# Two-layer graph message passing over 200000 edges with per-node normalisation

A Trainium2 kernel in raw Bass, and a series of changes to it. Each change is traced through the code, then its result is given.

The kernel projects the 49 blocks of node rows in `X` through `XT` into the DRAM tables `tabP` and `tabQ`, in 13 chunks. The tensor engine multiplies into banks 4 and 5, a second engine copies each result into a `PT` slot, and the sync engine stores that slot, with `s_tab` holding back the reuse of a slot. The function `edges` walks 391 groups of 512 edges: indirect DMAs gather `tabQ` rows into ten `Q` slots, windows of `tabP` go to `PB`, and the tensor engine sums the rectified messages per node window, which the vector engine adds into `AC`. A flag read at run time chooses between this path and a general one that accumulates into `sumD`. The function `update` then normalises the node rows, and counted semaphores order work between the engines.

## The inputs

The reference program's inputs, by name, type and shape:

~~~text
x: float32 [6250, 128]
src: int32 [200000]
dst: int32 [200000]
edge_attr_128: float32 [200000, 128]
L0_gnn_u: float32 [64, 128]
L0_gnn_W1: float32 [128, 512]
L0_gnn_b1: float32 [128]
L0_gnn_W2: float32 [128, 384]
L0_gnn_b2: float32 [128]
L1_gnn_msg_w1: float32 [384, 128]
L1_gnn_msg_b1: float32 [128]
L1_gnn_msg_w2: float32 [128, 128]
L1_gnn_msg_b2: float32 [128]
L1_gnn_upd_w1: float32 [256, 128]
L1_gnn_upd_b1: float32 [128]
L1_gnn_upd_w2: float32 [128, 128]
L1_gnn_upd_b2: float32 [128]
~~~

## The kernel

This version passes the check below. Parts that the changes do not touch are left out, as marked.

~~~python
import concourse.bass as bass
from concourse import mybir
from contextlib import ExitStack
F32 = mybir.dt.float32
BF16 = mybir.dt.bfloat16
I32 = mybir.dt.int32
ALU = mybir.AluOpType
ACT = mybir.ActivationFunctionType
AX = mybir.AxisListType.X
N = 6250
E = 200000
D = 128
P = 128
J = 4
GE = P * J
NG = -(-E // GE)
GFULL = E // GE
OVER = NG * GE - E
LAST = E - GE
W = 64
NB = -(-N // P)
NP = NB * P
NT = NP + P
TRASH = NT
NA = NT + P
VOID = NP + 7
NBT = N - (NB - 1) * P
EPS = 1e-5
CH = [(b, min(4, NB - b)) for b in range(0, NB, 4)]
NC = len(CH)
GB = [(b * P, min(P, NG - b * P)) for b in range(-(-NG // P))]
R_EA, R_PB, R_BC, R_Q, R_ST, R_S, R_M = 6, 4, 2, 10, 3, 6, 3
PF = R_Q - 2
def build(nc, a, out):
    ctx = ExitStack()
    with ctx:
        def sb(name, shape, dt=F32):
            return ctx.enter_context(nc.sbuf_tensor(name, shape, dt))
        def sem(name):
            return ctx.enter_context(nc.semaphore(name))
        def sems(name, n):
            return [sem(f"{name}{i}") for i in range(n)]
        tabP = [nc.dram_tensor(f"tabP{l}", [NT, D], F32) for l in range(2)]
        tabQ = [nc.dram_tensor(f"tabQ{l}", [NT, D], F32) for l in range(2)]
        relD = nc.dram_tensor("relD", [NG, GE], BF16)
        sumD = [nc.dram_tensor(f"sumD{l}", [NA, D + 1], F32) for l in range(2)]
        bank = [ctx.enter_context(nc.psum_tensor(f"bank{i}", [P, 512], F32)) for i in range(8)]
# ... lines 48 to 69 left out
        Q = Qr[:, :].rearrange("p (r j d) -> p r j d", r=R_Q, j=J)
        X = sb("X", [P, NB, D])
        XT = sb("XT", [P, NP])
        AC = sb("AC", [P, 2, NT])
# ... lines 74 to 83 left out
        BIG = sb("BIG", [P, 12160])
        def carve(at, shape, dt=F32):
            n = 1
            for s in shape:
                n *= s
            w = n * (2 if dt == BF16 else 4) // 4
            v = BIG[:, at:at + w]
            if dt != F32:
                v = v.bitcast(dt)
            if len(shape) == 2:
                v = v.rearrange("p (a b) -> p a b", b=shape[1])
            if len(shape) == 3:
                v = v.rearrange("p (a b c) -> p a b c", b=shape[1], c=shape[2])
            return v, at + w
# ... lines 98 to 102 left out
        w1, at = carve(at, [4, D])
        w2, at = carve(at, [3, D])
        mwT, at = carve(at, [D])
        w1d, at = carve(at, [D])
        k3, at = carve(at, [3, 5, D], BF16)
        k3f, at = carve(at, [4, D])
        PT, at = carve(12160 - 8 * D, [2, 4 * D])
        es = []
        for l in range(2):
            v = {n: sems(f"{n}{l}_", r) for n, r in (("ea", R_EA), ("pb", R_PB), ("bc", R_BC), ("q", R_Q))}
            v.update((n, sem(f"{n}{l}")) for n in ("T", "cp", "C", "st", "s", "tt", "rl", "A", "ag", "gg", "gsc"))
            es.append(v)
        gs = [{"ea": v["ea"][0], "all": v["ea"][1], "g": v["gg"], "sc": v["gsc"],
               "ct": v["pb"][0], "bt": v["pb"][1], "bv": v["pb"][2], "idx": v["bc"][0], "v": v["bc"][1],
               "T": v["T"], "c": v["cp"], "C": v["C"], "d": v["st"], "dT": v["s"], "h": v["tt"],
               "G": v["rl"], "Gs": v["A"], "done": v["ag"], "own": v["pb"][3]} for v in es]
        s_fl = [sem(f"s_fl{l}") for l in range(2)]
        s_tab = [[sems(f"s_tab{l}{t}_", 2) for t in range(2)] for l in range(2)]
        def table_products(e, c, l, t, ready, freed):
            b, n = CH[c]
            if c >= 2:
                e.wait_ge(freed, c - 1)
            for k in range(n):
                last = e.matmul(bank[4 + c % 2][:, k * D:(k + 1) * D], XT[:, (b + k) * P:(b + k + 1) * P],
                                wab[l][:, t * D:(t + 1) * D], start=True, stop=True)
            last.then_inc(ready, 1)
        def table_copy(e, c, l, t, ready, freed):
            n = CH[c][1]
            e.wait_ge(ready, c + 1)
            if c >= 2:
                e.wait_ge(s_tab[l][t][c % 2], 16 * (c // 2))
            o, i = PT[:, c % 2, 0:n * D], bank[4 + c % 2][:, 0:n * D]
            (e.copy if e is nc.scalar else e.tensor_copy)(o, i).then_inc(freed, 1)
        def table_store(e, c, l, t, freed):
            b, n = CH[c]
            e.wait_ge(freed, c + 1)
            tab = (tabP, tabQ)[t][l]
            e.dma_start(tab[b * P:(b + n) * P, :].rearrange("(b p) d -> p b d", p=P),
                        PT[:, c % 2, 0:n * D].rearrange("p (b d) -> p b d", d=D)).then_inc(s_tab[l][t][c % 2], 16)
        def table_stored(e, l, t):
            for h in range(2):
                e.wait_ge(s_tab[l][t][h], 16 * len(range(h, NC, 2)))
        def gathers(e, l, g0, g1):
            for g in range(g0, g1):
                if g >= R_Q:
                    e.wait_ge(es[l]["tt"], g - R_Q + 1)
                for j in range(J):
                    e.indirect_dma_start(Q[:, g % R_Q, j, :], None, tabQ[l][:, :],
                                         bass.IndirectOffsetOnAxis(ap=srcE[:, g, j:j + 1], axis=0)).then_inc(es[l]["q"][g % R_Q], 16)
        def edge_rows(e, t, v, s):
            e.dma_start(t[:, 0:3, :], v[0:3 * P * GE].rearrange("(b g e) -> g b e", b=3, e=GE)).then_inc(s, 16)
            m = GFULL - 3 * P
            e.dma_start(t[0:m, 3, :], v[3 * P * GE:GFULL * GE].rearrange("(g e) -> g e", e=GE)).then_inc(s, 16)
            e.dma_start(t[m:m + 1, 3, :], v[LAST:E].rearrange("(g e) -> g e", e=GE)).then_inc(s, 16)
        def by_tile(t):
            return t.rearrange("g b (j p) -> g b j p", p=P)
        def by_edge(t):
            return t.rearrange("g b (p j) -> g b j p", j=J)
        SPAN = [(P, b) for b in range(3)] + [(NG - 3 * P, 3)]
        def number_transposes(e, fr, gb, q):
            g0, n = GB[gb]
            for j in range(J):
                last = e.transpose(bank[q][:, j * P:j * P + n], fr[0:n, gb, j * P:(j + 1) * P], ident[0:n, 0:n])
            return last
        def number_copy(e, to, gb, q):
            g0, n = GB[gb]
            return e.tensor_copy(to[:, g0:g0 + n, :].rearrange("p g j -> p j g"),
                                 bank[q][:, :].rearrange("p (j g) -> p j g", j=J)[:, :, 0:n])
        s_ed, s_w, s_id, s_idn, s_cst, s_sr, s_st, s_se, s_wt, s_wc, s_xt, s_xc, s_xz, s_q, s_qv, s_zero, s_row, s_z, s_u2 = (
            sem(n) for n in ("s_ed", "s_w", "s_id", "s_idn", "s_cst", "s_sr", "s_st", "s_se", "s_wt", "s_wc", "s_xt",
                             "s_xc", "s_xz", "s_q", "s_qv", "s_zero", "s_row", "s_z", "s_u2"))
        s_xs = sems("s_xs", 4)
        XCH = [(0, 16), (16, 32), (32, NB - 1)]
        with nc.Block() as block:
            @block.sync
            def _(e):
                e.dma_start(w1.rearrange("p a d -> p (a d)"), a["L0_gnn_W1"]).then_inc(s_w, 16)
                for i, (b0, b1) in enumerate(XCH):
                    e.dma_start(X[:, b0:b1, :], a["x"][b0 * P:b1 * P, :].rearrange("(b p) d -> p b d", p=P)).then_inc(s_xs[i], 16)
                    if b0 == 0:
                        edge_rows(e, sR, a["src"], s_ed)
                e.wait_ge(s_xz, 1)
                e.dma_start(X[0:NBT, NB - 1, :], a["x"][(NB - 1) * P:N, :]).then_inc(s_xs[3], 16)
                edge_rows(e, dR, a["dst"], s_row)
                for c in range(NC):
                    table_store(e, c, 0, 1, s_qv)
                table_stored(e, 0, 1)
                e.wait_ge(s_row, 16 * (3 + 12))
                e.wait_ge(s_z, 16 * 6)
            @block.scalar
            def _(e):
                e.dma_start(w2.rearrange("p a d -> p (a d)"), a["L0_gnn_W2"]).then_inc(s_row, 16)
                for r, n in enumerate(("L0_gnn_b1", "L0_gnn_b2", "L1_gnn_msg_b1", "L1_gnn_msg_b2", "L1_gnn_upd_b2")):
                    e.dma_start(rows[0:1, r, :], a[n].rearrange("(a d) -> a d", a=1)).then_inc(s_row, 16)
                e.dma_start(ucol[:, :], a["L0_gnn_u"][0, :].rearrange("(d a) -> d a", a=1)).then_inc(s_row, 16)
                e.dma_start(ub1c[:, :], a["L1_gnn_upd_b1"].rearrange("(d a) -> d a", a=1)).then_inc(s_row, 16)
                e.dma_start(mw1[:, :, :], a["L1_gnn_msg_w1"].rearrange("(a p) d -> p a d", p=P)).then_inc(s_row, 16)
                e.dma_start(mw2[:, 0:D], a["L1_gnn_msg_w2"]).then_inc(s_row, 16)
                e.dma_start(mw2[:, D:D + 1], a["L1_gnn_msg_b2"].rearrange("(d a) -> d a", a=1)).then_inc(s_row, 16)
                e.dma_start(uw1[:, :, :], a["L1_gnn_upd_w1"].rearrange("(a p) d -> p a d", p=P)).then_inc(s_row, 16)
                e.wait_ge(s_zero, 1)
                for t in (*tabP, *tabQ):
                    e.dma_start(t[NP:NT, :], zero[:, 0:D]).then_inc(s_z, 16)
                for t in sumD:
                    e.dma_start(t.rearrange("(b p) d -> p b d", p=P), zero[:, :].unsqueeze(1).broadcast_to([P, NA // P, D + 1])).then_inc(s_z, 16)
                for c, (b, n) in enumerate(CH):
                    e.wait_ge(s_xt, c + 1)
                    e.copy(XT[:, b * P:(b + n) * P], bank[2 + c % 2][:, 0:n * P]).then_inc(s_xc, 1)
            @block.gpsimd
            def _(e):
                e.memset(ident[:, :], 0.0).then_inc(s_id, 1)
                e.wait_ge(s_id, 1)
                e.affine_select(out=ident[:, :], in_=ident[:, :], compare_op=ALU.not_equal, fill=1.0, base=0,
                                pattern=[[-1, P]], channel_multiplier=1).then_inc(s_idn, 1)
                e.memset(zero[:, :], 0.0).then_inc(s_zero, 1)
                e.memset(ones[:, :], 1.0).then_inc(s_cst, 1)
                e.memset(onesb[:, :], 1.0).then_inc(s_cst, 1)
                e.memset(low[:, :], 1.0).then_inc(s_id, 1)
                e.iota(iotaf[:, :], pattern=[[1, W]], base=0, channel_multiplier=0,
                       allow_small_or_imprecise_dtypes=True).then_inc(s_cst, 1)
                e.iota(iotap[:, :], pattern=[[1, 1]], base=0, channel_multiplier=1,
                       allow_small_or_imprecise_dtypes=True).then_inc(s_cst, 1)
                e.iota(startI[:, :], pattern=[[GE, NG]], base=0, channel_multiplier=0).then_inc(s_id, 1)
                e.wait_ge(s_id, 3)
                e.affine_select(out=low[:, :], in_=low[:, :], compare_op=ALU.is_gt, fill=0.0, base=0,
                                pattern=[[-1, P]], channel_multiplier=1).then_inc(s_cst, 1)
                e.memset(startI[0:1, NG - 1:NG], LAST).then_inc(s_cst, 1)
                e.dma_start(uw2[:, :], a["L1_gnn_upd_w2"]).then_inc(s_u2, 16)
                e.wait_ge(s_u2, 16)
            @block.vector
            def _(e):
                e.memset(X[96:P, NB - 1, :], 0.0).then_inc(s_xz, 1)
                e.memset(stat[:, :], 0.0).then_inc(s_xz, 1)
                e.wait_ge(s_wt, 1)
                e.tensor_copy(wab[0][:, 0:2 * D], bank[6][:, 0:2 * D])
                e.tensor_copy(wc[0][:, :], bank[6][:, 2 * D:3 * D])
                e.tensor_copy(w1d[:, :], bank[6][:, 3 * D:4 * D]).then_inc(s_wc, 1)
                e.wait_ge(s_ed, 48)
                for r, b in SPAN:
                    e.tensor_copy(by_tile(srcR)[0:r, b], by_edge(sR)[0:r, b]).then_inc(s_sr, 1)
                for gb in range(len(GB)):
                    e.wait_ge(s_st, gb + 1)
                    number_copy(e, srcE, gb, gb % 2).then_inc(s_se, 1)
                for c in range(NC):
                    table_copy(e, c, 0, 1, s_q, s_qv)
                e.memset(AC[:, :, :], 0.0).then_inc(s_xz, 1)
            @block.tensor
            def _(e):
                e.wait_ge(s_idn, 1)
                e.wait_ge(s_w, 16)
                for k in range(4):
                    last = e.transpose(bank[6][:, k * D:(k + 1) * D], w1[:, k, :], ident[:, :])
                last.then_inc(s_wt, 1)
                def xt(c):
                    b, n = CH[c]
                    for i, (b0, b1) in enumerate(XCH + [(NB - 1, NB)]):
                        if b0 < b + n and b < b1:
                            e.wait_ge(s_xs[i], 16)
                    if c >= 2:
                        e.wait_ge(s_xc, c - 1)
                    for k in range(n):
                        last = e.transpose(bank[2 + c % 2][:, k * P:(k + 1) * P], X[:, b + k, :], ident[:, :])
                    last.then_inc(s_xt, 1)
                xt(0)
                xt(1)
                for gb in range(len(GB)):
                    e.wait_ge(s_sr, gb + 1)
                    if gb >= 2:
                        e.wait_ge(s_se, gb - 1)
                    number_transposes(e, srcR, gb, gb % 2).then_inc(s_st, 1)
                e.wait_ge(s_wc, 1)
                for c in range(NC):
                    e.wait_ge(s_xc, c + 1)
                    table_products(e, c, 0, 1, s_q, s_qv)
                    if c + 2 < NC:
                        xt(c + 2)
        s_v, s_relv, s_mask, s_et, s_ee, s_rd, s_w2, s_w3, s_c0, s_c1, s_c2, s_vt, s_p, s_pv, s_k, s_kd = (
            sem(n) for n in ("s_v", "s_relv", "s_mask", "s_et", "s_ee", "s_rd", "s_w2", "s_w3", "s_c0", "s_c1", "s_c2",
                             "s_vt", "s_p", "s_pv", "s_k", "s_kd"))
        with nc.Block(no_gpsimd_drain=True) as block:
            @block.gpsimd
            def _(e):
                e.wait_ge(s_relv, 1)
                m = NG - 3 * P
                for t, v in ((relR, -1.0), (relB, -1.0), (absR, float(VOID))):
                    w = t[0:m, 3, :].rearrange("g (j p) -> g j p", p=P)[:, :, 0:OVER // J]
                    last = e.affine_select(out=w, in_=w, compare_op=ALU.not_equal, fill=v, base=-(m - 1),
                                           pattern=[[0, J], [0, OVER // J]], channel_multiplier=1)
                last.then_inc(s_mask, 1)
                gathers(e, 0, 0, PF)
            @block.vector
            def _(e):
                cnt = [0]
                def link(ins):
                    ins.then_inc(s_v, 1)
                    cnt[0] += 1
                    e.wait_ge(s_v, cnt[0])
# ... lines 300 to 302 left out
                for r, b in SPAN:
                    e.tensor_scalar(by_tile(relR)[0:r, b], by_edge(dR)[0:r, b], basF[0:r, b:b + 1], None, ALU.subtract)
                    e.tensor_scalar(by_tile(relB)[0:r, b], by_edge(dR)[0:r, b], basF[0:r, b:b + 1], None, ALU.subtract)
                    last = e.tensor_copy(by_tile(absR)[0:r, b], by_edge(dR)[0:r, b])
# ... lines 307 to 312 left out
                link(e.tensor_scalar(vio[:, 4:8], stat[:, 4:8], 0.0, None, ALU.is_lt))
                e.tensor_reduce(vsum[:, :], vio[:, :], AX, ALU.add).then_inc(s_relv, 1)
                e.tensor_copy(wab[1][:, 0:D], mw1[:, 1, :])
                e.tensor_copy(wab[1][:, D:2 * D], mw1[:, 0, :])
# ... lines 317 to 348 left out
            def _(e):
                for c in range(NC):
                    table_copy(e, c, 0, 0, s_p, s_pv)
            @block.tensor
            def _(e):
                for k in range(3):
                    e.transpose(bank[7][:, k * D:(k + 1) * D], w2[:, k, :], ident[:, :])
                e.transpose(bank[7][:, 3 * D:4 * D], mw2[:, 0:D], ident[:, :]).then_inc(s_w2, 1)
                for c in range(3):
                    table_products(e, c, 0, 0, s_p, s_pv)
                e.wait_ge(s_w3, 1)
                e.matmul(bank[6][0:1, 0:D], ucol[:, :], w1d[:, :], start=True, stop=True)
                e.matmul(bank[6][0:1, D:2 * D], ucol[:, :], w2T[:, 2, :], start=True, stop=True)
                e.matmul(bank[6][0:1, 2 * D:3 * D], mw2[:, D:D + 1], uw1[:, 1, :], start=True, stop=True)
                e.matmul(bank[6][:, 3 * D:4 * D], mwT[:, :], uw1[:, 1, :], start=True, stop=True).then_inc(s_c0, 1)
                e.wait_ge(s_c1, 1)
                e.matmul(bank[3][:, :], ones[0:1, :], crow[0:1, :, :].rearrange("p a d -> p (a d)"), start=True, stop=True).then_inc(s_c2, 1)
                for gb, (g0, n) in enumerate(GB):
                    e.transpose(bank[2][0:1, gb * P:gb * P + n], basF[0:n, gb:gb + 1], ident[0:n, 0:n])
                e.wait_ge(s_relv, 1)
                e.matmul(bank[7][0:1, 0:1], ones[:, 0:1], vsum[:, :], start=True, stop=True).then_inc(s_vt, 1)
                e.wait_ge(s_mask, 1)
                for i, fr in enumerate((relR, absR)):
                    for gb in range(len(GB)):
                        q = i * len(GB) + gb
                        if q >= 2:
                            e.wait_ge(s_ee, q - 1)
                        number_transposes(e, fr, gb, q % 2).then_inc(s_et, 1)
                for c in range(3, NC):
                    table_products(e, c, 0, 0, s_p, s_pv)
            @block.sync
            def _(e):
                for c in range(3):
                    table_store(e, c, 0, 0, s_pv)
                e.wait_ge(s_mask, 1)
                e.dma_start(relD[0:3 * P, :].rearrange("(b g) e -> g b e", g=P), relB[:, 0:3, :]).then_inc(s_rd, 16)
                e.dma_start(relD[3 * P:NG, :], relB[0:NG - 3 * P, 3, :]).then_inc(s_rd, 16)
                e.wait_ge(s_k, 2)
                for h in range(3):
                    e.dma_start(K3[h:h + 1, :], k3[0:1, h, :, :].rearrange("p a d -> p (a d)")).then_inc(s_kd, 16)
                for c in range(3, NC):
                    table_store(e, c, 0, 0, s_pv)
                table_stored(e, 0, 0)
                e.wait_ge(s_rd, 32)
                e.wait_ge(s_kd, 48)
        at = 0
        g_ea, at = carve(at, [J, D])
        g_P, at = carve(at, [D])
# ... lines 397 to 407 left out
        g_iC, at = carve(at, [1], I32)
        g_all, at = carve(at, [NB, D + 1])
        g_ct, at = carve(at, [2, P])
        def hold(e, l, s, value):
            e.wait_ge(s, value)
            e.sem_inc(gs[l]["own"], 1)
        def general_sync(e, l):
            q = gs[l]
            with e.Fori(0, NG) as i:
                hold(e, l, q["T"], i * J + 1)
                first = e.value_load(startI[0:1, bass.ds(i, 1)], min_val=0, max_val=LAST)
                e.dma_start(g_ea.rearrange("p j d -> p (j d)"),
                            a["edge_attr_128"][bass.ds(first, GE), :].rearrange("(p j) d -> p (j d)", j=J)).then_inc(q["ea"], 16)
            e.wait_ge(q["done"], NG * J + 1)
            e.dma_start(g_all, sumD[l][0:NP, :].rearrange("(b p) d -> p b d", p=P)).then_inc(q["all"], 16)
        def general_gpsimd(e, l):
            q = gs[l]
            for r in range(PF):
                e.wait_ge(es[l]["q"][r], 16 * J)
            e.sem_inc(q["done"], 1)
            with e.Fori(0, NG) as i:
                hold(e, l, q["idx"], i + 1)
                for j in range(J):
                    hold(e, l, q["h"], i * J + (j + 1))
                    for tab, to, ix in ((tabP, g_P, g_iD), (tabQ, g_Q, g_iS)):
                        e.indirect_dma_start(to, None, tab[l][:, :],
                                             bass.IndirectOffsetOnAxis(ap=ix[:, j:j + 1], axis=0)).then_inc(q["g"], 16)
                    hold(e, l, q["Gs"], i * J + (j + 1))
                    e.indirect_dma_start(sumD[l][:, :], bass.IndirectOffsetOnAxis(ap=g_iC[:, 0:1], axis=0), g_G, None,
                                         compute_op=ALU.add, bounds_check=NA - 1).then_inc(q["sc"], 16)
                    e.wait_ge(q["sc"], i * (16 * J) + 16 * (j + 1))
                    e.sem_inc(q["done"], 1)
        def general_scalar(e, l):
# ... lines 441 to 445 left out
        def general_tensor(e, l):
            q = gs[l]
            e.sem_inc(q["T"], 1)
            with e.Fori(0, NG) as i:
                e.wait_ge(q["ea"], i * 16 + 16)
                for j in range(J):
                    e.wait_ge(q["h"], i * J + (j + 1))
# ... lines 453 to 465 left out
        def general_vector(e, l):
# ... lines 467 to 470 left out
            with e.Fori(0, NG) as i:
# ... lines 472 to 475 left out
                for j in range(J):
# ... lines 477 to 481 left out
                    e.wait_ge(q["done"], i * J + (j + 1))
                    e.tensor_copy(g_d, g_iD[:, j:j + 1].broadcast_to([P, P])).then_inc(q["d"], 1)
                    e.wait_ge(q["dT"], i * J + (j + 1))
                    link(e.tensor_scalar(g_e, bank[2][:, 0:P], g_d[:, 0:1], None, ALU.is_equal))
# ... lines 486 to 488 left out
                    link(e.tensor_tensor(g_k[:, 3:4], g_k[:, 2:3], g_k[:, 1:2], ALU.mult))
                    link(e.tensor_tensor(g_iC, g_k[:, 3:4], g_d[:, 0:1], ALU.add))
                    e.wait_ge(q["C"], i * J + (j + 1))
                    e.wait_ge(q["g"], i * (32 * J) + 32 * (j + 1))
                    link(e.tensor_tensor(g_u, bank[1][:, 0:D], g_P, ALU.add))
                    link(e.tensor_tensor(g_u, g_u, g_Q, ALU.add))
                    link(e.tensor_tensor(g_u, g_u, cb[:, l, :], ALU.add))
                    e.tensor_scalar(g_h[:, 0:D], g_u, 0.0, None, ALU.max).then_inc(q["h"], 1)
                    e.wait_ge(q["G"], i * J + (j + 1))
                    e.tensor_copy(g_G, bank[3][:, 0:D + 1]).then_inc(q["Gs"], 1)
            e.wait_ge(q["all"], 16)
            t = 2 - l
            for b in range(NB):
                if b >= 2:
                    e.wait_ge(q["bt"], b - 1)
                e.tensor_copy(g_ct[:, b % 2, :], g_all[:, b, D:D + 1].broadcast_to([P, P])).then_inc(q["ct"], 1)
                if b:
                    e.wait_ge(q["bt"], b)
                    e.tensor_copy(AC[:, 0:t, (b - 1) * P:b * P], bank[(b - 1) % 2][:, 0:t * P].rearrange("p (t n) -> p t n", n=P)).then_inc(q["bv"], 1)
            e.wait_ge(q["bt"], NB)
            e.tensor_copy(AC[:, 0:t, (NB - 1) * P:NP], bank[(NB - 1) % 2][:, 0:t * P].rearrange("p (t n) -> p t n", n=P)).then_inc(q["bv"], 1)
        def edges(l):
            at = 0
# ... lines 512 to 524 left out
            def start(g):
                return g * GE if g < GFULL else LAST
            ctl = 2 if l == 0 else 1
            with nc.Block() as block:
                @block.sync
                def _(e):
                    ok = e.value_load(flagI[0:1, 0:1], min_val=0, max_val=1)
                    with e.If(ok):
                        for g in range(NG):
                            if g >= R_EA:
                                e.wait_ge(v_T, g - R_EA + 1)
                            e.dma_start(ea[:, g % R_EA, :], eav[start(g):start(g) + GE, :].rearrange("(p j) d -> p (j d)", j=J)).then_inc(v_ea[g % R_EA], 16)
                            if g % 4 == 0:
                                k = g // 4
                                n = min(4, NG - g)
                                if k >= R_BC:
                                    e.wait_ge(v_st, 4 * (k - R_BC) + 4)
                                e.dma_start(bc[0:W, k % R_BC, 0:n * GE], relD[g:g + n, :].rearrange("g e -> (g e)").unsqueeze(0).broadcast_to([W, n * GE])).then_inc(v_bc[k % R_BC], 16)
                            if g >= R_PB:
                                e.wait_ge(v_C, g - R_PB + 1)
                            base = e.value_load(baseI[0:1, g:g + 1], min_val=0, max_val=N - 1)
                            e.dma_start(PB[0:W, g % R_PB, :], tabP[l][bass.ds(base, W), :]).then_inc(v_pb[g % R_PB], 16)
                    with e.Else():
                        general_sync(e, l)
                @block.gpsimd
                def _(e):
                    ok = e.value_load(flagI[0:1, 0:1], min_val=0, max_val=1)
                    with e.If(ok):
                        gathers(e, l, PF, NG)
                    with e.Else():
                        general_gpsimd(e, l)
                @block.scalar
                def _(e):
                    ok = e.value_load(flagI[0:1, 0:1], min_val=0, max_val=1)
                    with e.If(ok):
                        for i in range(NG + 2):
                            if i < NG:
                                e.wait_ge(v_T, i + 1)
                                if i >= 2:
                                    e.wait_ge(v_C, i - 1)
                                e.copy(eT[:, i % 2, :], bank[i % 2][:, :]).then_inc(v_cp, 1)
                            g = i - 2
                            if g >= 0:
                                e.wait_ge(v_tt, g + 1)
                                m = M[:, g % R_M, :, :].rearrange("p j d -> p (j d)")
                                e.activation(m, m, ACT.Relu).then_inc(v_rl, 1)
                    with e.Else():
                        general_scalar(e, l)
                @block.vector
                def _(e):
                    ok = e.value_load(flagI[0:1, 0:1], min_val=0, max_val=1)
                    with e.If(ok):
                        for r in range(R_ST):
                            e.memset(ST[W:W + 1, r, :], 1.0)
                        for r in range(R_PB):
                            e.tensor_copy(PB[W:W + 1, r, :], cb[W:W + 1, l, :])
                        for i in range(NG + 3):
                            if i < NG:
                                k = i // 4
                                if i % 4 == 0:
                                    e.wait_ge(v_bc[k % R_BC], 16 * (k // R_BC + 1))
                                if i >= R_ST:
                                    e.wait_ge(v_C, i - R_ST + 1)
                                e.tensor_tensor(ST[0:W, i % R_ST, :], bank[6][0:W, W:W + 1].broadcast_to([W, GE]),
                                                bc[0:W, k % R_BC, (i % 4) * GE:(i % 4 + 1) * GE], ALU.is_equal).then_inc(v_st, 1)
                                if i >= R_S:
                                    e.wait_ge(v_A, i - R_S + 1)
                                rel = relE[:, i, :].unsqueeze(2).broadcast_to([P, J, W])
                                io = bank[6][:, 0:W].unsqueeze(1).broadcast_to([P, J, W])
                                if l == 0:
                                    e.tensor_tensor(S16[:, i % R_S, :, :], io, rel, ALU.is_equal)
                                e.tensor_tensor(S[:, i % R_S, :, :], io, rel, ALU.is_equal).then_inc(v_s, 1)
                            g = i - 1
                            if 0 <= g < NG:
                                e.wait_ge(v_C, g + 1)
                                e.wait_ge(v_q[g % R_Q], 64 * (g // R_Q + 1))
                                if g >= R_M:
                                    e.wait_ge(v_A, g - R_M + 1)
                                e.tensor_tensor(M[:, g % R_M, :, :].rearrange("p j d -> p (j d)"), bank[2 + g % 2][:, :],
                                                Q[:, g % R_Q, :, :].rearrange("p j d -> p (j d)"), ALU.add).then_inc(v_tt, 1)
                            g = i - 3
                            if g >= 0:
                                base = e.value_load(baseI[0:1, g:g + 1], min_val=0, max_val=N - 1)
                                e.wait_ge(v_A, g + 1)
                                if g:
                                    e.wait_ge(v_ag, g)
                                acc = AC[:, 0:ctl, bass.ds(base, W)]
                                e.tensor_tensor(acc, acc, bank[4 + g % 2][:, 0:ctl * W].rearrange("p (t w) -> p t w", w=W),
                                                ALU.add).then_inc(v_ag, 1)
                    with e.Else():
                        general_vector(e, l)
                @block.tensor
                def _(e):
                    ok = e.value_load(flagI[0:1, 0:1], min_val=0, max_val=1)
                    with e.If(ok):
                        for i in range(NG + 3):
                            if i < NG:
                                e.wait_ge(v_ea[i % R_EA], 16 * (i // R_EA + 1))
                                if i >= 2:
                                    e.wait_ge(v_cp, i - 1)
                                for j in range(J):
                                    last = e.transpose(bank[i % 2][:, j * P:(j + 1) * P], ea[:, i % R_EA, j * D:(j + 1) * D], ident[:, :])
                                last.then_inc(v_T, 1)
                            g = i - 1
                            if 0 <= g < NG:
                                e.wait_ge(v_cp, g + 1)
                                e.wait_ge(v_st, g + 1)
                                e.wait_ge(v_pb[g % R_PB], 16 * (g // R_PB + 1))
                                if g >= 2:
                                    e.wait_ge(v_tt, g - 1)
                                for j in range(J):
                                    c = bank[2 + g % 2][:, j * D:(j + 1) * D]
                                    e.matmul(c, eT[:, g % 2, j * P:(j + 1) * P], wc[l][:, :], start=True, stop=False)
                                    last = e.matmul(c, ST[0:W + 1, g % R_ST, j * P:(j + 1) * P], PB[0:W + 1, g % R_PB, :], start=False, stop=True)
                                last.then_inc(v_C, 1)
                            g = i - 3
                            if g >= 0:
                                e.wait_ge(v_rl, g + 1)
                                e.wait_ge(v_s, g + 1)
                                if g >= 2:
                                    e.wait_ge(v_ag, g - 1)
                                for j in range(J):
                                    last = e.matmul(bank[4 + g % 2][:, 0:W], M[:, g % R_M, j, :], S[:, g % R_S, j, :], start=(j == 0), stop=(j == J - 1))
                                if l == 0:
                                    for j in range(J):
                                        last = e.matmul(bank[4 + g % 2][:, W:2 * W], onesb[:, :], S16[:, g % R_S, j, :], start=(j == 0), stop=(j == J - 1))
                                last.then_inc(v_A, 1)
                    with e.Else():
                        general_tensor(e, l)
# ... lines 654 to 665 left out
        def update(l):
# ... lines 667 to 675 left out
            with nc.Block() as block:
# ... lines 677 to 697 left out
                    def q1(c):
                        e.wait_ge(x_tc, c + 1)
                        table_products(e, c, 1, 1, x_q, x_qv)
# ... lines 701 to 724 left out
                def _(e):
                    cnt = [0]
                    def link(ins):
                        ins.then_inc(x_v, 1)
                        cnt[0] += 1
                        e.wait_ge(x_v, cnt[0])
                    def mean(c):
                        w, b = CH[c][1] * P, CH[c][0] * P
                        if c >= 2:
                            e.wait_ge(x_u, c - 1)
                        e.tensor_tensor(SnT[:, c % 2, 0:w], AC[:, 0, b:b + w], AC[:, 1, b:b + w], ALU.mult).then_inc(x_s, 1)
                    def first(c):
                        b, n = CH[c]
                        h = c % 3
                        e.wait_ge(x_y, c + 1)
                        if c >= 3:
                            e.wait_ge(x_n, c - 2)
                        ps = bank[c % 2][:, 0:n * D].rearrange("p (b d) -> p b d", d=D)
                        if l == 0:
                            ins = e.scalar_tensor_tensor(out=Y[:, h, 0:n, :], in0=ps, scalar=0.0, in1=X[:, b:b + n, :],
                                                         op0=ALU.max, op1=ALU.add)
                        else:
                            ins = e.tensor_tensor(Y[:, h, 0:n, :], ps, X[:, b:b + n, :], ALU.add)
                        ins.then_inc(x_f, 1)
                        e.wait_ge(x_f, c + 1)
                        for k in range(n):
                            last = e.bn_stats(st6[:, h, k, :], Y[:, h, k, :])
                        link(last)
                        for k in range(n):
                            last = e.bn_aggr(mv[:, h, k, :], st6[:, h, k, :])
                        link(last)
                        e.tensor_scalar(rs[:, h, 0:n], mv[:, h, 0:n, 1], EPS, None, ALU.add).then_inc(x_var, 1)
                    def second(c):
                        n, h = CH[c][1], c % 3
                        e.wait_ge(x_sd, c + 1)
                        link(e.reciprocal(sd[:, h, 0:n], rs[:, h, 0:n]))
                        e.scalar_tensor_tensor(out=nm[:, h, 0:n], in0=mv[:, h, 0:n, 0], scalar=-1.0, in1=sd[:, h, 0:n],
                                               op0=ALU.mult, op1=ALU.mult).then_inc(x_nm, 1)
                    if l == 0:
                        steps((0, first), (1, second))
                    else:
                        steps((0, mean), (1, first), (2, second))
                @block.scalar
                def _(e):
                    def relu(c):
                        w, h = CH[c][1] * P, c % 2
                        e.wait_ge(x_u, c + 1)
                        if c >= 2:
                            e.wait_ge(x_y, c - 1)
                        e.activation(uT[:, h, 0:w], bank[4 + h][:, 0:w], ACT.Relu, bias=ub1c[:, :]).then_inc(x_qv, 1)
                    def root(c):
                        n, h = CH[c][1], c % 3
                        e.wait_ge(x_var, c + 1)
                        e.activation(rs[:, h, 0:n], rs[:, h, 0:n], ACT.Sqrt).then_inc(x_sd, 1)
                    def norm(c):
                        b, n = CH[c]
                        h = c % 3
                        e.wait_ge(x_nm, c + 1)
                        if l == 1 and c >= 2:
                            e.wait_ge(x_o[c % 2], 16 * (c // 2))
                        to = X[:, b:b + n, :] if l == 0 else O[:, c % 2, 0:n, :]
                        for k in range(n):
                            last = e.activation(to[:, k, :], Y[:, h, k, :], ACT.Identity, bias=nm[:, h, k:k + 1], scale=sd[:, h, k:k + 1])
                        last.then_inc(x_n, 1)
                    def xt_copy(c):
                        b, n = CH[c]
                        e.wait_ge(x_t, c + 1)
                        e.copy(XT[:, b * P:(b + n) * P], bank[2 + c % 2][:, 0:n * P]).then_inc(x_tc, 1)
                    def q_copy(c):
                        table_copy(e, c, 1, 1, x_q, x_qv)
                    if l == 0:
                        steps((0, root), (1, norm), (2, xt_copy), (3, q_copy))
                    else:
                        steps((0, relu), (1, root), (2, norm))
                @block.gpsimd
                def _(e):
                    if l == 0:
                        return
                    for c, (b, n) in enumerate(CH):
                        if c >= 2:
                            e.wait_ge(x_u, c - 1)
                        e.tensor_scalar(ind[0:3, c % 2, 0:n * P], AC[0:3, 1, b * P:(b + n) * P], 1.5, None, ALU.is_lt).then_inc(x_i, 1)
                @block.sync
                def _(e):
                    if l == 0:
                        for c in range(NC):
                            table_store(e, c, 1, 1, x_qv)
                        table_stored(e, 1, 1)
                        return
                    for c, (b, n) in enumerate(CH):
                        e.wait_ge(x_n, c + 1)
                        if b + n < NB:
                            e.dma_start(out[b * P:(b + n) * P, :].rearrange("(b p) d -> p b d", p=P), O[:, c % 2, 0:n, :]).then_inc(x_o[c % 2], 16)
                        else:
                            e.dma_start(out[b * P:N, :], O[0:N - b * P, c % 2, 0, :]).then_inc(x_o[c % 2], 16)
                    for h in range(2):
                        e.wait_ge(x_o[h], 16 * len(range(h, NC, 2)))
        def between():
            b_p, b_pv, b_r = sem("b_p"), sem("b_pv"), sem("b_r")
            with nc.Block(no_gpsimd_drain=True) as block:
                @block.gpsimd
                def _(e):
                    gathers(e, 1, 0, PF)
                @block.tensor
                def _(e):
                    for c in range(NC):
                        table_products(e, c, 1, 0, b_p, b_pv)
                @block.scalar
                def _(e):
                    for c in range(NC):
                        table_copy(e, c, 1, 0, b_p, b_pv)
                @block.sync
                def _(e):
                    for c in range(NC):
                        table_store(e, c, 1, 0, b_pv)
                    table_stored(e, 1, 0)
                @block.vector
                def _(e):
                    e.tensor_scalar(AC[:, 1, :], AC[:, 1, :], 0.5, None, ALU.max).then_inc(b_r, 1)
                    e.memset(AC[:, 0, :], 0.0)
                    e.tensor_tensor(X[:, :, :], X[:, :, :], cb[:, 3:4, :].broadcast_to([P, NB, D]), ALU.add)
                    e.wait_ge(b_r, 1)
                    e.reciprocal(AC[:, 1, :], AC[:, 1, :])
        update(0)
        between()
        edges(1)
        update(1)
_INS = ["x", "src", "dst", "edge_attr_128", "L0_gnn_u", "L0_gnn_W1", "L0_gnn_b1", "L0_gnn_W2", "L0_gnn_b2",
        "L1_gnn_msg_w1", "L1_gnn_msg_b1", "L1_gnn_msg_w2", "L1_gnn_msg_b2", "L1_gnn_upd_w1", "L1_gnn_upd_b1",
        "L1_gnn_upd_w2", "L1_gnn_upd_b2"]
def kernel(**inputs):
# ... lines 856 to 861 left out
    for name in _INS:
        v = _np.ascontiguousarray(inputs[name])
        arrays[f"in_{name}"] = v
        args[name] = nc.dram_tensor(f"in_{name}", v.shape, _mybir.dt.from_np(v.dtype), kind="ExternalInput").ap()
    out = nc.dram_tensor("out_0", (N, D), _mybir.dt.float32, kind="ExternalOutput").ap()
# ... lines 867 to 870 left out
~~~

## The check

Each version is built for the chip and then run in the instruction-level simulator with its race detector on. The run must end, and the outputs must be finite and agree with the reference within bounds. A version can fail by a data race (a PSUM bank conflict among them), a semaphore race, a deadlock, NaN or inf, wrong values, a read of memory that it has not written, or a refusal by the build. The simulator fills memory that was never written with NaN and refuses most reads of bytes that still belong to an earlier tile.

## Change 1, to the kernel above

~~~diff
--- before.py
+++ after.py
@@ -168,21 +168,20 @@
             g0, n = GB[gb]
             return e.tensor_copy(to[:, g0:g0 + n, :].rearrange("p g j -> p j g"),
                                  bank[q][:, :].rearrange("p (j g) -> p j g", j=J)[:, :, 0:n])
-        s_ed, s_w, s_id, s_idn, s_cst, s_sr, s_st, s_se, s_wt, s_wc, s_xt, s_xc, s_xz, s_q, s_qv, s_zero, s_row, s_z, s_u2 = (
-            sem(n) for n in ("s_ed", "s_w", "s_id", "s_idn", "s_cst", "s_sr", "s_st", "s_se", "s_wt", "s_wc", "s_xt",
+        s_ed, s_w, s_x, s_id, s_idn, s_cst, s_sr, s_st, s_se, s_wt, s_wc, s_xt, s_xc, s_xz, s_q, s_qv, s_zero, s_row, s_z, s_u2 = (
+            sem(n) for n in ("s_ed", "s_w", "s_x", "s_id", "s_idn", "s_cst", "s_sr", "s_st", "s_se", "s_wt", "s_wc", "s_xt",
                              "s_xc", "s_xz", "s_q", "s_qv", "s_zero", "s_row", "s_z", "s_u2"))
-        s_xs = sems("s_xs", 4)
         XCH = [(0, 16), (16, 32), (32, NB - 1)]
         with nc.Block() as block:
             @block.sync
             def _(e):
                 e.dma_start(w1.rearrange("p a d -> p (a d)"), a["L0_gnn_W1"]).then_inc(s_w, 16)
-                for i, (b0, b1) in enumerate(XCH):
-                    e.dma_start(X[:, b0:b1, :], a["x"][b0 * P:b1 * P, :].rearrange("(b p) d -> p b d", p=P)).then_inc(s_xs[i], 16)
+                for b0, b1 in XCH:
+                    e.dma_start(X[:, b0:b1, :], a["x"][b0 * P:b1 * P, :].rearrange("(b p) d -> p b d", p=P)).then_inc(s_x, 16)
                     if b0 == 0:
                         edge_rows(e, sR, a["src"], s_ed)
                 e.wait_ge(s_xz, 1)
-                e.dma_start(X[0:NBT, NB - 1, :], a["x"][(NB - 1) * P:N, :]).then_inc(s_xs[3], 16)
+                e.dma_start(X[0:NBT, NB - 1, :], a["x"][(NB - 1) * P:N, :]).then_inc(s_x, 16)
                 edge_rows(e, dR, a["dst"], s_row)
                 for c in range(NC):
                     table_store(e, c, 0, 1, s_qv)
@@ -255,9 +254,8 @@
                 last.then_inc(s_wt, 1)
                 def xt(c):
                     b, n = CH[c]
-                    for i, (b0, b1) in enumerate(XCH + [(NB - 1, NB)]):
-                        if b0 < b + n and b < b1:
-                            e.wait_ge(s_xs[i], 16)
+                    last = b + n
+                    e.wait_ge(s_x, 16 * (1 if last <= 16 else 2 if last <= 32 else 3 if last < NB else 4))
                     if c >= 2:
                         e.wait_ge(s_xc, c - 1)
                     for k in range(n):
~~~

The change replaces the four semaphores `s_xs`, one per load of `X`, with a single `s_x` that `xt` waits on at cumulative counts. Two things are to be checked: whether each count of `s_x` that `xt` waits for can be reached only once the blocks of `X` it transposes have landed, and whether the thresholds 16, 32 and `NB` match the loads that cover each chunk.

Four loads on the sync queue each add 16 to `s_x`: blocks 0 to 15, 16 to 31, 32 to 47, and block 48. Between them the sync engine waits only for `e.wait_ge(s_xz, 1)`, which the vector engine's first memset meets, and never for an earlier load. All four can therefore be in flight while the tensor engine stands in `xt(0)` at `s_x >= 16`. The Trainium skill's DMA page states that a transfer runs on up to 16 engines that finish independently, that completion is not FIFO per issuing engine, and that a later transfer sharing the semaphore can fill an earlier one's count. The 16 can thus be made up by other loads, block 48's included, with blocks 0 to 3 still unwritten.

The thresholds are 16 for chunks 0 to 3, 32 for chunks 4 to 7, 48 for chunks 8 to 11 and 64 for chunk 12. They name the right number of loads. Only 64 requires all four; the smaller counts do not say which loads have landed, so the wait in `xt(0)` is a semaphore race.

Verdict: it fails with a semaphore race.

Result: the version failed with a semaphore race.

~~~text
SemaphoreRace: PE (I-228) waits for semaphore $178 s_x >= 16, which can be met by SP (I-53) (incremented it to 16) and also by SP (I-60) (incremented it to 64): on hardware the wait may pass after either.
~~~

## Change 2, to the kernel above

~~~diff
--- before.py
+++ after.py
@@ -361,6 +361,8 @@
                 e.matmul(bank[6][0:1, D:2 * D], ucol[:, :], w2T[:, 2, :], start=True, stop=True)
                 e.matmul(bank[6][0:1, 2 * D:3 * D], mw2[:, D:D + 1], uw1[:, 1, :], start=True, stop=True)
                 e.matmul(bank[6][:, 3 * D:4 * D], mwT[:, :], uw1[:, 1, :], start=True, stop=True).then_inc(s_c0, 1)
+                for c in range(3, NC):
+                    table_products(e, c, 0, 0, s_p, s_pv)
                 e.wait_ge(s_c1, 1)
                 e.matmul(bank[3][:, :], ones[0:1, :], crow[0:1, :, :].rearrange("p a d -> p (a d)"), start=True, stop=True).then_inc(s_c2, 1)
                 for gb, (g0, n) in enumerate(GB):
@@ -374,11 +376,9 @@
                         if q >= 2:
                             e.wait_ge(s_ee, q - 1)
                         number_transposes(e, fr, gb, q % 2).then_inc(s_et, 1)
-                for c in range(3, NC):
-                    table_products(e, c, 0, 0, s_p, s_pv)
             @block.sync
             def _(e):
-                for c in range(3):
+                for c in range(NC):
                     table_store(e, c, 0, 0, s_pv)
                 e.wait_ge(s_mask, 1)
                 e.dma_start(relD[0:3 * P, :].rearrange("(b g) e -> g b e", g=P), relB[:, 0:3, :]).then_inc(s_rd, 16)
~~~

The change moves the tensor engine's `table_products` for chunks 3 onward ahead of the `s_c1` wait, and widens the sync engine's first `table_store` loop to all chunks. Two things are to be checked: whether the waits on `s_p`, `s_pv` and `s_tab` can all be met in the new order, and whether every `table_store` in the sync block reads its `PT` slot while that slot holds chunk `c`.

A product of chunk c >= 2 waits for `s_pv` at c - 1. A copy waits for `s_p` at c + 1 and, from chunk 2 on, for the store two chunks back. A store waits for `s_pv` at c + 1. With products and stores both running 0 to 12, each of these waits names an earlier step, so this chain advances to chunk 12.

The sync block still holds its later loop `for c in range(3, NC):`, so chunks 3 to 12 are stored twice. Once `s_pv` has reached 13, `PT` slot 1 holds chunk 11, and the repeated store of chunk 3 puts that data in chunk 3's rows. This wrong value shows only when outputs are compared.

The race stops the run before that. Copy 12 waited for slot 0 at 96 and copy 11 for slot 1 at 80, so the first stores of chunks 0 to 10 have landed. Nothing waited for the first store of chunk 11, which brings slot 1 to 96. Its repeat writes blocks 44 to 47 of `tabP[0]` again, and the skill's DMA page says that sharing a queue does not order two DMAs.

Verdict: it fails with a data race.

Result: the version failed with a data race.

~~~text
RaceCondition: Single-core race (core 0)
WRITE(tabP0) without proper synchronization with prior op WRITE(tabP0) that updates s_tab00_1 to 96, but this WRITE only waited on s_tab00_1 >= 80. Both are SDMA packets (numbered per (queue, engine) ring, over the whole run, in the order their producers registered them): prior is packets on HWDGE queue of SP (qSPDynamicHW) engines 0,1,2,3,4,5,6,7,8,9,10,11,12,13,14,15 (#33 on engine 0); current is packets on HWDGE queue of SP (qSPDynamicHW) engines 0,1,2,3,4,5,6,7,8,9,10,11,12,13,14,15 (#48 on engine 0): same ring (engine 0), but no packet from #33 up to (not including) #48 carries DMB or WB, [cut]
[cut]
~~~

## Change 3, to the kernel above

This one passes the check and is taken as given; a later change starts from it.

~~~diff
--- before.py
+++ after.py
@@ -243,9 +243,9 @@
                 for gb in range(len(GB)):
                     e.wait_ge(s_st, gb + 1)
                     number_copy(e, srcE, gb, gb % 2).then_inc(s_se, 1)
+                e.memset(AC[:, :, :], 0.0)
                 for c in range(NC):
                     table_copy(e, c, 0, 1, s_q, s_qv)
-                e.memset(AC[:, :, :], 0.0).then_inc(s_xz, 1)
             @block.tensor
             def _(e):
                 e.wait_ge(s_idn, 1)
@@ -282,6 +282,7 @@
         with nc.Block(no_gpsimd_drain=True) as block:
             @block.gpsimd
             def _(e):
+                gathers(e, 0, 0, 4)
                 e.wait_ge(s_relv, 1)
                 m = NG - 3 * P
                 for t, v in ((relR, -1.0), (relB, -1.0), (absR, float(VOID))):
@@ -289,7 +290,7 @@
                     last = e.affine_select(out=w, in_=w, compare_op=ALU.not_equal, fill=v, base=-(m - 1),
                                            pattern=[[0, J], [0, OVER // J]], channel_multiplier=1)
                 last.then_inc(s_mask, 1)
-                gathers(e, 0, 0, PF)
+                gathers(e, 0, 4, PF)
             @block.vector
             def _(e):
                 cnt = [0]
~~~

## Change 4, on top of change 3

This one passes the check and is taken as given; later changes start from it.

~~~diff
--- before.py
+++ after.py
@@ -29,7 +29,7 @@
 CH = [(b, min(4, NB - b)) for b in range(0, NB, 4)]
 NC = len(CH)
 GB = [(b * P, min(P, NG - b * P)) for b in range(-(-NG // P))]
-R_EA, R_PB, R_BC, R_Q, R_ST, R_S, R_M = 6, 4, 2, 10, 3, 6, 3
+R_EA, R_PB, R_BC, R_Q, R_ST, R_S, R_M, R_PT = 6, 4, 2, 10, 3, 6, 3, 4
 PF = R_Q - 2
 def build(nc, a, out):
     ctx = ExitStack()
@@ -106,18 +106,18 @@
         w1d, at = carve(at, [D])
         k3, at = carve(at, [3, 5, D], BF16)
         k3f, at = carve(at, [4, D])
-        PT, at = carve(12160 - 8 * D, [2, 4 * D])
+        PT, at = carve(12160 - R_PT * 4 * D, [R_PT, 4 * D])
         es = []
         for l in range(2):
             v = {n: sems(f"{n}{l}_", r) for n, r in (("ea", R_EA), ("pb", R_PB), ("bc", R_BC), ("q", R_Q))}
             v.update((n, sem(f"{n}{l}")) for n in ("T", "cp", "C", "st", "s", "tt", "rl", "A", "ag", "gg", "gsc"))
             es.append(v)
-        gs = [{"ea": v["ea"][0], "all": v["ea"][1], "g": v["gg"], "sc": v["gsc"],
+        gs = [{"ea": v["ea"][0], "all": v["ea"][1], "z": v["ea"][2], "g": v["gg"], "sc": v["gsc"],
                "ct": v["pb"][0], "bt": v["pb"][1], "bv": v["pb"][2], "idx": v["bc"][0], "v": v["bc"][1],
                "T": v["T"], "c": v["cp"], "C": v["C"], "d": v["st"], "dT": v["s"], "h": v["tt"],
                "G": v["rl"], "Gs": v["A"], "done": v["ag"], "own": v["pb"][3]} for v in es]
         s_fl = [sem(f"s_fl{l}") for l in range(2)]
-        s_tab = [[sems(f"s_tab{l}{t}_", 2) for t in range(2)] for l in range(2)]
+        s_tab = [[sems(f"s_tab{l}{t}_", R_PT) for t in range(2)] for l in range(2)]
         def table_products(e, c, l, t, ready, freed):
             b, n = CH[c]
             if c >= 2:
@@ -129,19 +129,19 @@
         def table_copy(e, c, l, t, ready, freed):
             n = CH[c][1]
             e.wait_ge(ready, c + 1)
-            if c >= 2:
-                e.wait_ge(s_tab[l][t][c % 2], 16 * (c // 2))
-            o, i = PT[:, c % 2, 0:n * D], bank[4 + c % 2][:, 0:n * D]
+            if c >= R_PT:
+                e.wait_ge(s_tab[l][t][c % R_PT], 16 * (c // R_PT))
+            o, i = PT[:, c % R_PT, 0:n * D], bank[4 + c % 2][:, 0:n * D]
             (e.copy if e is nc.scalar else e.tensor_copy)(o, i).then_inc(freed, 1)
         def table_store(e, c, l, t, freed):
             b, n = CH[c]
             e.wait_ge(freed, c + 1)
             tab = (tabP, tabQ)[t][l]
             e.dma_start(tab[b * P:(b + n) * P, :].rearrange("(b p) d -> p b d", p=P),
-                        PT[:, c % 2, 0:n * D].rearrange("p (b d) -> p b d", d=D)).then_inc(s_tab[l][t][c % 2], 16)
+                        PT[:, c % R_PT, 0:n * D].rearrange("p (b d) -> p b d", d=D)).then_inc(s_tab[l][t][c % R_PT], 16)
         def table_stored(e, l, t):
-            for h in range(2):
-                e.wait_ge(s_tab[l][t][h], 16 * len(range(h, NC, 2)))
+            for h in range(R_PT):
+                e.wait_ge(s_tab[l][t][h], 16 * len(range(h, NC, R_PT)))
         def gathers(e, l, g0, g1):
             for g in range(g0, g1):
                 if g >= R_Q:
@@ -188,7 +188,7 @@
                     table_store(e, c, 0, 1, s_qv)
                 table_stored(e, 0, 1)
                 e.wait_ge(s_row, 16 * (3 + 12))
-                e.wait_ge(s_z, 16 * 6)
+                e.wait_ge(s_z, 16 * 4)
             @block.scalar
             def _(e):
                 e.dma_start(w2.rearrange("p a d -> p (a d)"), a["L0_gnn_W2"]).then_inc(s_row, 16)
@@ -203,8 +203,6 @@
                 e.wait_ge(s_zero, 1)
                 for t in (*tabP, *tabQ):
                     e.dma_start(t[NP:NT, :], zero[:, 0:D]).then_inc(s_z, 16)
-                for t in sumD:
-                    e.dma_start(t.rearrange("(b p) d -> p b d", p=P), zero[:, :].unsqueeze(1).broadcast_to([P, NA // P, D + 1])).then_inc(s_z, 16)
                 for c, (b, n) in enumerate(CH):
                     e.wait_ge(s_xt, c + 1)
                     e.copy(XT[:, b * P:(b + n) * P], bank[2 + c % 2][:, 0:n * P]).then_inc(s_xc, 1)
@@ -362,6 +360,8 @@
                 e.matmul(bank[6][0:1, D:2 * D], ucol[:, :], w2T[:, 2, :], start=True, stop=True)
                 e.matmul(bank[6][0:1, 2 * D:3 * D], mw2[:, D:D + 1], uw1[:, 1, :], start=True, stop=True)
                 e.matmul(bank[6][:, 3 * D:4 * D], mwT[:, :], uw1[:, 1, :], start=True, stop=True).then_inc(s_c0, 1)
+                for c in range(3, NC):
+                    table_products(e, c, 0, 0, s_p, s_pv)
                 e.wait_ge(s_c1, 1)
                 e.matmul(bank[3][:, :], ones[0:1, :], crow[0:1, :, :].rearrange("p a d -> p (a d)"), start=True, stop=True).then_inc(s_c2, 1)
                 for gb, (g0, n) in enumerate(GB):
@@ -375,11 +375,9 @@
                         if q >= 2:
                             e.wait_ge(s_ee, q - 1)
                         number_transposes(e, fr, gb, q % 2).then_inc(s_et, 1)
-                for c in range(3, NC):
-                    table_products(e, c, 0, 0, s_p, s_pv)
             @block.sync
             def _(e):
-                for c in range(3):
+                for c in range(NC):
                     table_store(e, c, 0, 0, s_pv)
                 e.wait_ge(s_mask, 1)
                 e.dma_start(relD[0:3 * P, :].rearrange("(b g) e -> g b e", g=P), relB[:, 0:3, :]).then_inc(s_rd, 16)
@@ -387,8 +385,6 @@
                 e.wait_ge(s_k, 2)
                 for h in range(3):
                     e.dma_start(K3[h:h + 1, :], k3[0:1, h, :, :].rearrange("p a d -> p (a d)")).then_inc(s_kd, 16)
-                for c in range(3, NC):
-                    table_store(e, c, 0, 0, s_pv)
                 table_stored(e, 0, 0)
                 e.wait_ge(s_rd, 32)
                 e.wait_ge(s_kd, 48)
@@ -412,8 +408,19 @@
         def hold(e, l, s, value):
             e.wait_ge(s, value)
             e.sem_inc(gs[l]["own"], 1)
+        s_fc = sem("s_fc")
+        def last_terms(e, c):
+            b, n = CH[c]
+            w = AC[:, 1, b * P:(b + n) * P]
+            e.tensor_scalar(w, w, 0.5, None, ALU.max).then_inc(s_fc, 1)
+            x = X[:, b:b + n, :]
+            e.tensor_tensor(x, x, cb[:, 3:4, :].broadcast_to([P, n, D]), ALU.add)
+            e.wait_ge(s_fc, c + 1)
+            e.reciprocal(w, w)
         def general_sync(e, l):
             q = gs[l]
+            e.dma_start(sumD[l].rearrange("(b p) d -> p b d", p=P),
+                        zero[:, :].unsqueeze(1).broadcast_to([P, NA // P, D + 1])).then_inc(q["z"], 16)
             with e.Fori(0, NG) as i:
                 hold(e, l, q["T"], i * J + 1)
                 first = e.value_load(startI[0:1, bass.ds(i, 1)], min_val=0, max_val=LAST)
@@ -423,6 +430,7 @@
             e.dma_start(g_all, sumD[l][0:NP, :].rearrange("(b p) d -> p b d", p=P)).then_inc(q["all"], 16)
         def general_gpsimd(e, l):
             q = gs[l]
+            e.wait_ge(q["z"], 16)
             for r in range(PF):
                 e.wait_ge(es[l]["q"][r], 16 * J)
             e.sem_inc(q["done"], 1)
~~~

## Change 5, on top of change 4

~~~diff
--- before.py
+++ after.py
@@ -288,7 +288,7 @@
                     last = e.affine_select(out=w, in_=w, compare_op=ALU.not_equal, fill=v, base=-(m - 1),
                                            pattern=[[0, J], [0, OVER // J]], channel_multiplier=1)
                 last.then_inc(s_mask, 1)
-                gathers(e, 0, 4, PF)
+                gathers(e, 0, 0, PF)
             @block.vector
             def _(e):
                 cnt = [0]
@@ -360,8 +360,6 @@
                 e.matmul(bank[6][0:1, D:2 * D], ucol[:, :], w2T[:, 2, :], start=True, stop=True)
                 e.matmul(bank[6][0:1, 2 * D:3 * D], mw2[:, D:D + 1], uw1[:, 1, :], start=True, stop=True)
                 e.matmul(bank[6][:, 3 * D:4 * D], mwT[:, :], uw1[:, 1, :], start=True, stop=True).then_inc(s_c0, 1)
-                for c in range(3, NC):
-                    table_products(e, c, 0, 0, s_p, s_pv)
                 e.wait_ge(s_c1, 1)
                 e.matmul(bank[3][:, :], ones[0:1, :], crow[0:1, :, :].rearrange("p a d -> p (a d)"), start=True, stop=True).then_inc(s_c2, 1)
                 for gb, (g0, n) in enumerate(GB):
@@ -375,9 +373,11 @@
                         if q >= 2:
                             e.wait_ge(s_ee, q - 1)
                         number_transposes(e, fr, gb, q % 2).then_inc(s_et, 1)
+                for c in range(3, NC):
+                    table_products(e, c, 0, 0, s_p, s_pv)
             @block.sync
             def _(e):
-                for c in range(NC):
+                for c in range(3):
                     table_store(e, c, 0, 0, s_pv)
                 e.wait_ge(s_mask, 1)
                 e.dma_start(relD[0:3 * P, :].rearrange("(b g) e -> g b e", g=P), relB[:, 0:3, :]).then_inc(s_rd, 16)
@@ -506,6 +506,9 @@
                     e.wait_ge(q["G"], i * J + (j + 1))
                     e.tensor_copy(g_G, bank[3][:, 0:D + 1]).then_inc(q["Gs"], 1)
             e.wait_ge(q["all"], 16)
+            if l == 1:
+                for c in range(NC):
+                    last_terms(e, c)
             t = 2 - l
             for b in range(NB):
                 if b >= 2:
@@ -611,6 +614,8 @@
                                     e.wait_ge(v_A, g - R_M + 1)
                                 e.tensor_tensor(M[:, g % R_M, :, :].rearrange("p j d -> p (j d)"), bank[2 + g % 2][:, :],
                                                 Q[:, g % R_Q, :, :].rearrange("p j d -> p (j d)"), ALU.add).then_inc(v_tt, 1)
+                            if l == 1 and i % 16 == 15 and i // 16 < NC:
+                                last_terms(e, i // 16)
                             g = i - 3
                             if g >= 0:
                                 base = e.value_load(baseI[0:1, g:g + 1], min_val=0, max_val=N - 1)
@@ -829,7 +834,7 @@
                     for h in range(2):
                         e.wait_ge(x_o[h], 16 * len(range(h, NC, 2)))
         def between():
-            b_p, b_pv, b_r = sem("b_p"), sem("b_pv"), sem("b_r")
+            b_p, b_pv = sem("b_p"), sem("b_pv")
             with nc.Block(no_gpsimd_drain=True) as block:
                 @block.gpsimd
                 def _(e):
@@ -849,11 +854,7 @@
                     table_stored(e, 1, 0)
                 @block.vector
                 def _(e):
-                    e.tensor_scalar(AC[:, 1, :], AC[:, 1, :], 0.5, None, ALU.max).then_inc(b_r, 1)
                     e.memset(AC[:, 0, :], 0.0)
-                    e.tensor_tensor(X[:, :, :], X[:, :, :], cb[:, 3:4, :].broadcast_to([P, NB, D]), ALU.add)
-                    e.wait_ge(b_r, 1)
-                    e.reciprocal(AC[:, 1, :], AC[:, 1, :])
         update(0)
         between()
         edges(1)
~~~

The change moves the work on `AC[:, 1]` and `X` from `between` into `last_terms` calls within `edges(1)`, and edits the ranges and places of `gathers`, `table_products` and `table_store`. Two things are to be checked: whether the sync block stores every `tabP` chunk that `table_stored` counts, and whether each `Q` slot is filled once per use, so that counts on `es[0]["q"]` match.

The version it starts from has a single `tabP` store loop in this sync block, and this change cuts it to `range(3)`. `table_stored(e, 0, 0)` wants 64 on slot 0 and 48 on each of slots 1 to 3, yet chunks 0 to 2 give 16, 16, 16 and 0. The copy of chunk 7 also waits for 16 on slot 3, which no store supplies. This block cannot end, but a deadlock is established only when every engine has stopped.

The gpsimd block still opens with `gathers(e, 0, 0, 4)`, which sends four DMAs of 16 into each of `Q` slots 0 to 3. After `s_relv` and the masks it now runs `gathers(e, 0, 0, PF)`, starting again at group 0. The only wait inside `gathers` applies from group 10 on, and the `s_relv` wait concerns the vector engine, so nothing waits on `es[0]["q"][0]` between the two fills.

The second gather of group 0 thus rewrites `Q` slot 0, `j` = 0, while the first may still be writing, a data race met while other engines still advance. The slot's count also reaches 128, the value that group 10 waits for.

Verdict: it fails with a data race.

Result: the version failed with a data race.

~~~text
RaceCondition: Single-core race (core 0)
WRITE(Qr) without proper synchronization with prior op WRITE(Qr) that updates q0_0 to 16, but this WRITE only waited on q0_0 >= 0. Both are SDMA packets (numbered per (queue, engine) ring, over the whole run, in the order their producers registered them): prior is packets on SWDGE queue 0 (qPoolDynamic) engines 0,1,2,3,4,5,6,7,8,9,10,11,12,13,14,15 (#1 on engine 0); current is packets on SWDGE queue 0 (qPoolDynamic) engines 0,1,2,3,4,5,6,7,8,9,10,11,12,13,14,15 (#17 on engine 0): same ring (engine 0), but no packet from #1 up to (not including) #17 carries DMB or WB, and a bit on the later pac [cut]
[cut]
~~~
